# A change to a kernel

A Trainium2 kernel in Tile for eight cores. Each change is traced through the code before it is run; then its result is given, and at the end why.

## The inputs

From the reference program:

~~~python
kernel_name = 'mk_seq_preln_d2_jaxref_r8_d79041'
~~~

The reference program's inputs, by name, type and shape, before any split over the cores:

~~~text
L0_attn_x: bfloat16 [1, 2048, 128]
L0_attn_Wq: bfloat16 [128, 128]
L0_attn_Wk: bfloat16 [128, 128]
L0_attn_Wv: bfloat16 [128, 128]
L0_attn_Wo: bfloat16 [128, 128]
L0_ffn_router_w: bfloat16 [8, 128]
L0_ffn_gate_w: bfloat16 [8, 352, 128]
L0_ffn_up_w: bfloat16 [8, 352, 128]
L0_ffn_down_w: bfloat16 [8, 128, 352]
L1_attn_w_qkv: bfloat16 [128, 3072]
L1_attn_w_conv: bfloat16 [16, 1, 13, 1]
L1_attn_w_fc: bfloat16 [1024, 128]
L1_attn_b_fc: bfloat16 [128]
L1_ffn_gate_w: bfloat16 [8, 128]
L1_ffn_wg: bfloat16 [8, 64, 128]
L1_ffn_wu: bfloat16 [8, 64, 128]
L1_ffn_wd: bfloat16 [8, 128, 64]
L1_ffn_sg: bfloat16 [64, 128]
L1_ffn_su: bfloat16 [64, 128]
L1_ffn_sd: bfloat16 [128, 64]
~~~

## The kernel

This version passes the check below. Parts that the changes do not touch are left out, as marked.

~~~python
import numpy as np
import ml_dtypes
import concourse.bass as bass
from concourse import mybir
BF = mybir.dt.bfloat16
FH = mybir.dt.float16
F32 = mybir.dt.float32
ACT = mybir.ActivationFunctionType
ALU = mybir.AluOpType
AX = mybir.AxisListType
LNEXP = "natural_log_exp_and_others"
GROUPS = [list(range(8))]
CORES = ("core_a", "core_b", "hbm")
NEG = -30000.0
def input_shard_spec():
    return {
        "L0_ffn_gate_w": (CORES, None, None),
        "L0_ffn_up_w": (CORES, None, None),
        "L0_ffn_down_w": (CORES, None, None),
        "L1_attn_w_fc": (CORES, None),
        "L1_ffn_wg": (CORES, None, None),
        "L1_ffn_wu": (CORES, None, None),
        "L1_ffn_wd": (CORES, None, None),
    }
def _slopes():
    return np.power(2.0, -8.0 * np.linspace(0.0, 1.0, 16)).astype(np.float32)
def _tables():
# ... lines 28 to 31 left out
    kc[..., 5] = 1.0
    pos = (128 * np.arange(3)[None, :] + np.arange(128)[:, None] - 192).astype(np.float32)
    al = -pos[:, :, None] * sl[None, None, :]
    hi = al.astype(b).astype(np.float32)
    mid = (al - hi).astype(b).astype(np.float32)
    lo = (al - hi - mid).astype(b).astype(np.float32)
    kc[..., 1], kc[..., 2], kc[..., 3] = hi, mid, lo
    i = np.arange(128)
    a, j = i[:, None] % 32, np.arange(32)[None, :]
    msk = np.concatenate([np.where(j >= a, 0.0, NEG), np.where(j < a, 0.0, NEG)], axis=1)
    k, q = i[:, None], i[None, :]
    tri = np.concatenate([np.where(k >= q, 0.0, NEG), np.where(k < q, 0.0, NEG)], axis=1)
    win = np.concatenate([np.where(k >= q, 2.0, 0.0), np.where(k < q, 2.0, 0.0)], axis=1)
    cb = np.concatenate([kc.reshape(128, 384), msk, tri], axis=1)
    selm = np.zeros((128, 2, 16), np.float32)
    for r in range(6):
# ... lines 48 to 56 left out
    for p in range(8):
        for m in range(128):
# ... lines 59 to 61 left out
            if side == 1 and p < 7 and row < 6:
                rs[p, row, 1, m] = 1.0
    ch = np.concatenate([win, selm.reshape(128, 32)], axis=1)
    return cb, ch, vt, rs.reshape(8, 16, 256)
def kernel(tc, ins, outs):
    nc = tc.nc
    out = outs[0]
    V, S, G, T = nc.vector, nc.scalar, nc.gpsimd, nc.tensor
# ... lines 70 to 74 left out
    vpad = nc.dram_tensor("vpad_scratch", [2368], FH)
    ET = mybir.EngineType
    with tc.sbuf_pool(name="sb", bufs=1) as sb, tc.psum_pool(name="ps", bufs=1) as pp, tc.manual_schedule(
        engines={ET.PE, ET.Activation, ET.DVE, ET.Pool}
    ):
        def ps(shape, dt=F32, tag="ps", bufs=6, name="pst"):
            return pp.tile(shape, dt, tag=tag, bufs=bufs, name=name)
        def acc(shape, dt=F32, name="acc"):
            return pp.tile(shape, dt, tag="acc", bufs=2, name=name)
        def st(shape, dt, name):
            return sb.tile(shape, dt, name=name)
        def rt(shape, dt, tag, bufs):
            return sb.tile(shape, dt, name=tag, tag=tag, bufs=bufs)
        def mm(o, l, r, start=True, stop=True):
            T.matmul(o, lhsT=l, rhs=r, start=start, stop=stop, skip_group_check=True)
        pid = nc.sync.partition_id()
        pidg = G.partition_id()
        x3 = st([128, 3, 128], BF, "x3")
        xin = ins["L0_attn_x"]
        wl0 = st([128, 4, 128], BF, "wl0")
        for i, n in enumerate(("Wq", "Wk", "Wv")):
            S.dma_start(out=wl0[:, i, :], in_=ins["L0_attn_" + n][:, :])
        cb = st([128, 704], BF, "cb")
        S.dma_start(out=cb[:], in_=cb_d[:, :])
        nc.sync.dma_start(out=x3[:, 0:2, :], in_=xin[0, bass.ds(pid * 256, 256), :].rearrange("(t p) c -> p t c", p=128))
        nc.sync.dma_start(out=x3[:, 2, :], in_=xin[0, bass.ds((pid * 256 + 256) % 2048, 128), :])
        kconst = cb[:, 0:384].rearrange("p (c h e) -> p c h e", c=3, h=16)
# ... lines 102 to 116 left out
        nc.sync.dma_start(out=vt[:], in_=vt_d[bass.ds(pid, 1), :, :].rearrange("o p t -> (o p) t"))
        nc.sync.dma_start(out=wl0[:, 3, :], in_=ins["L0_attn_Wo"][:, :])
        qkvw = st([128, 3, 128], BF, "qkvw")
        nc.sync.dma_start(
# ... lines 121 to 138 left out
        nc.sync.dma_start(out=rselh[:], in_=rs_d[bass.ds(pid, 1), :, :].rearrange("o p t -> (o p) t"))
        bfc = st([128, 128], BF, "bfc")
        nc.sync.dma_start(out=bfc[:], in_=ins["L1_attn_b_fc"][:].unsqueeze(0).broadcast_to((128, 128)))
        S.preload_act_table_set(LNEXP)
        identf = st([128, 128], F32, "identf")
        G.memset(identf[:], 1.0)
        G.affine_select(out=identf[:], in_=identf[:], pattern=[[1, 128]], compare_op=ALU.is_equal, fill=0.0, base=0, channel_multiplier=-1)
        ident = st([128, 128], BF, "ident")
        V.tensor_copy(ident[:], identf[:])
        zer = st([128, 512], BF, "zer")
        V.memset(zer[:], 0.0)
        cen_t = st([128, 128], BF, "cen")
        V.tensor_scalar(cen_t[:], identf[:], -1.0 / 128, None, op0=ALU.add)
        cen = cen_t[:]
        identh = st([128, 128], FH, "identh")
        V.tensor_copy(identh[:], identf[:])
        mT = st([128, 256], BF, "mT")
        V.memset(mT[:], 0.0)
        mhalf = st([128, 1], F32, "mhalf")
        V.memset(mhalf[:], -0.5)
        epsc = st([128, 1], F32, "epsc")
        V.memset(epsc[:], 1e-5)
        qk = st([128, 3, 32, 32], BF, "qk")
        qp = qk[:, :, 0:16, :]
        kp = qk[:, :, 16:32, :]
        V.memset(qk[:, 0:2, 0:16, 24:32], 0.0)
        V.memset(qk[:, 0:2, 0:16, 25:29], 1.0)
        vaug = st([128, 3, 16, 17], FH, "vaug")
        V.memset(vaug[:, :, :, 16:17], 1.0)
        onesh = st([128, 4, 64], FH, "onesh")
        th = st([128, 16, 12], FH, "th")
# ... lines 170 to 184 left out
        for t in range(13):
            if t == 6:
                G.tensor_scalar(vph[:, t : t + 1], wcv[:, 12 - t : 13 - t], 1.0, None, op0=ALU.add)
            else:
                G.tensor_copy(vph[:, t : t + 1], wcv[:, 12 - t : 13 - t])
        nc.sync.dma_start(out=vpad[0:127].unsqueeze(0), in_=vz[0:1, 0:127])
        nc.sync.dma_start(out=vpad[127:2367].rearrange("(h n) -> h n", h=16), in_=vph[:, 0:140])
        band = st([128, 16, 140], FH, "band")
# ... lines 193 to 222 left out
        ) as cc:
            def allgather(k, dst, src):
                inc = cc.remote_dma_broadcast_einops(dst[:], src[:], remote_sem=cc.sems[k], repeat="R p f -> S p R f")
                cc.wait_inc(cc.sems[k], inc, acquire=[dst[:]])
            def run(tasks):
                for t in tasks:
                    t()
            def warm(n, t=None):
                w_ = ps([128, 512], name="warm") if t is None else t
                w2 = w_[:] if len(w_.shape) == 2 else w_[:].rearrange("p a b -> p (a b)")
                for _ in range(n):
                    mm(w2, ident[:, 0 : w_.shape[0]], zer[:, 0 : w2.shape[1]])
            qkvT = st([128, 3, 128], BF, "qkvT")
            fown = st([128, 2, 128], FH, "fown")
            shT = st([128, 2, 128], BF, "shT")
            rwT = st([128, 16], F32, "rwT")
            rwb = st([128, 16], BF, "rwb")
            wr0 = st([128, 8], F32, "wr0")
            xTf = st([128, 256], F32, "xTf")
            woT = st([128, 128], F32, "woT")
            bt = {}
            def b_gu_t(t, n):
                tp = ps([128, 352], BF, name="tp")
                for j in range(4):
                    T.transpose(tp[:, 88 * j : 88 * j + 88], t[:, j, :], ident[0:88, 0:88])
                bt[n] = tp
            def b_gu_c(n, o):
                S.copy(wa_own[:, o : o + 352], bt[n][:])
            def b_down_t():
                tp = ps([128, 3, 128], BF, name="tp")
                for j in range(3):
                    m = 96 if j == 2 else 128
                    T.transpose(tp[0:m, j, :], down_own[:, 128 * j : 128 * j + m], ident[:])
                bt["d"] = tp
            def b_down_c():
                tp = bt["d"]
                S.copy(wa_own[:, 704:960], tp[:, 0:2, :].rearrange("p a b -> p (a b)"))
                S.copy(wa_own[0:96, 960:1088], tp[0:96, 2, :])
                allgather(0, wa, wa_own)
            def b_qkvT():
                tp = ps([128, 4, 128], BF, name="tp")
                for i in range(3):
                    T.transpose(tp[:, i, :], qkvw[:, i, :], ident[:])
                T.transpose(tp[:, 3, :], wl0[:, 3, :], ident[:])
                S.copy(qkvT[:], tp[:, 0:3, :])
                S.copy(woT[:], tp[:, 3, :])
            def b_m():
                for hp in range(2):
                    m_ps = ps([128, 256], name="m_ps")
                    r = slice(64 * hp, 64 * hp + 64)
                    mm(m_ps[:, 0:128], qkvT[r, 0, :], qkvT[r, 1, :], start=True)
                    mm(m_ps[:, 128:256], qkvT[r, 1, :], qkvT[r, 0, :], start=False)
                    S.activation(wb_own[:, 256 * hp : 256 * hp + 256], m_ps[:], ACT.Copy, scale=0.125)
                allgather(1, wb, wb_own)
            def b_f():
                for hp in range(2):
                    f_ps = ps([128, 128], name="f_ps")
                    r = slice(64 * hp, 64 * hp + 64)
                    mm(f_ps[:], qkvT[r, 2, :], wfc[r, :])
                    S.copy(fown[:, hp, :], f_ps[:])
            def b_wc():
                tp = ps([128, 4, 128], BF, name="tp")
                T.transpose(tp[:, 0, :], f1w[:], ident[:])
                T.transpose(tp[:, 1, :], shw[:], ident[:])
                T.transpose(tp[0:64, 2, :], wds[:, 0, :], ident[:])
                T.transpose(tp[64:128, 2, :], wds[:, 0, :], ident[:])
                T.transpose(tp[0:64, 3, :], wds[:, 1, :], ident[:])
                f1T = st([128, 256], BF, "f1T")
                S.copy(f1T[:], tp[:, 0:2, :].rearrange("p a b -> p (a b)"))
                S.copy(wc_own[:, 128:256], tp[:, 2, :])
                S.copy(shT[0:64, 1, :], tp[0:64, 3, :])
                bt["f1T"] = f1T
            def b_wc2():
                f1T = bt["f1T"]
                c_ps = ps([128, 256], name="cen_ps")
                mm(c_ps[:], cen, f1T[:])
                S.copy(wc_own[:, 0:128], c_ps[:, 0:128])
                S.copy(shT[:, 0, :], c_ps[:, 128:256])
                allgather(2, wc, wc_own)
            def b_rw():
                tp = ps([128, 16], BF, name="tp")
                T.transpose(tp[:], rw[:], ident[0:16, 0:16])
                S.copy(rwb[:], tp[:])
            def b_rw2():
                c_ps = ps([128, 16], name="rw_ps")
                mm(c_ps[:], cen, rwb[:])
                S.copy(rwT[:], c_ps[:])
                o_ps = ps([128, 8], name="wr_ps")
                mm(o_ps[:], wof[:], rwT[:, 0:8])
                S.copy(wr0[:], o_ps[:])
                S.copy(xTf[:], xTb[:, 0:2, :].rearrange("p a b -> p (a b)"))
            def b_th():
                th_ps = ps([128, 16, 12], name="th_ps")
                mm(th_ps[:, :, 0:6], rselh[:, 0:128], band[0:16, :, 128:134])
                mm(th_ps[:, :, 6:12], rselh[:, 128:256], band[0:16, :, 122:128])
                for g in range(4):
                    S.copy(th[32 * g : 32 * g + 32, 4 * g : 4 * g + 4, :], th_ps[32 * g : 32 * g + 32, 4 * g : 4 * g + 4, :])
            def ln_stats(a, name):
                mv = st([128, 2], F32, name + "_mv")
                bs = st([128, 6], F32, name + "_bs")
                V.bn_stats(bs[:], a)
                V.bn_aggr(mv[:], bs[:])
                ve = st([128, 1], F32, name + "_ve")
                V.tensor_scalar(ve[:], mv[:, 1:2], 1e-5, None, op0=ALU.add)
                rstd = st([128, 1], F32, name + "_rstd")
                G.tensor_tensor(rstd[:], ve[:], mhalf[:], op=ALU.pow)
                return mv, rstd
            warm(6)
            G.tensor_copy(wof[:], wl0[:, 3, :])
            w_ps = ps([128, 384], BF, name="w_ps")
            for i in range(3):
                T.transpose(w_ps[:, 128 * i : 128 * i + 128], wl0[:, i, :], ident[:])
            wT = st([128, 384], BF, "wT")
            V.tensor_copy(wT[:], w_ps[:])
            wc_ps = ps([128, 384], name="wc_ps")
            mm(wc_ps[:], cen, wT[:])
            wch = st([128, 384], BF, "wch")
            S.copy(wch[:], wc_ps[:])
            x_ps = ps([128, 3, 128], BF, name="x_ps")
            for c in range(3):
                T.transpose(x_ps[:, c, :], x3[:, c, :], ident[:])
            xTb = st([128, 3, 128], BF, "xTb")
            V.tensor_copy(xTb[:], x_ps[:])
            wcl = st([128, 384], BF, "wcl")
            V.tensor_tensor(wcl[:], wc_ps[:], wch[:], op=ALU.subtract)
            mv0 = st([128, 3, 2], F32, "mv0")
            for c in range(3):
                bs = st([128, 6], F32, f"bs0_{c}")
                V.bn_stats(bs[:], x3[:, c, :])
                V.bn_aggr(mv0[:, c, :], bs[:])
            thr = st([128, 3], F32, "thr")
            V.tensor_scalar(thr[:], mv0[:, :, 1], 1e-5, 1e-12, op0=ALU.add, op1=ALU.mult)
            V.tensor_scalar(qk[:, 2, 16:32, 28], qk[:, 2, 16:32, 24], vt[:, 1:2], None, op0=ALU.mult)
            r_pss = []
            for c in range(3):
                r_ps = ps([128, 48, 8], name="r_ps")
                r_pss.append(r_ps)
            for w_, st_ in ((wch, True), (wcl, False)):
                for c in range(3):
                    mm(r_pss[c][:].rearrange("p a b -> p (a b)"), xTb[:, c, :], w_[:], start=st_, stop=not st_)
            kT = st([128, 4, 3, 128], BF, "kT")
            qT1 = st([128, 2, 4, 128], BF, "qT1")
            qT2 = st([128, 2, 4, 128], BF, "qT2")
            sq, ss, sc, qh = [st([128, 3, 32, 8], F32, "sq"), st([128, 3, 32], F32, "ss"), st([128, 3, 32], F32, "sc"), st([128, 3, 32, 8], F32, "qh")]
            def tr4(src, dst, eng):
                tp = ps([128, 4, 128], BF, name="tp")
                for g in range(4):
                    T.transpose(tp[:, g, :], src[:, 4 * g : 4 * g + 4, :], ident[:])
                (S.copy if eng is S else V.tensor_copy)(dst, tp[:])
            b_gu_t(gown, "g")
            b_gu_t(uown, "u")
            warm(4)
            for c in range(3):
                S.activation(sq[:, c], r_pss[c][:, 0:32, :], ACT.Square)
            b_gu_c("g", 0)
            b_gu_c("u", 352)
            b_down_t()
            warm(4)
            def q_ss(c):
                V.tensor_reduce(ss[:, c], sq[:, c], axis=AX.X, op=ALU.add)
                V.tensor_scalar(ss[:, c], ss[:, c], thr[:, c : c + 1], None, op0=ALU.max)
            def q_sc(lo, hi):
                S.activation(sc[:, lo:hi], ss[:, lo:hi], ACT.Ln)
                S.activation(sc[:, lo:hi], sc[:, lo:hi], ACT.Exp, scale=-0.5)
            def q_qh(c):
                V.tensor_tensor(qh[:, c], r_pss[c][:, 0:32, :], sc[:, c].unsqueeze(2).broadcast_to((128, 32, 8)), op=ALU.mult)
                S.copy(qk[:, c, :, 0:8], qh[:, c])
            def q_lo(c):
                G.tensor_copy(kp[:, c, :, 8:16], qk[:, c, 16:32, 0:8])
                if c < 2:
                    G.tensor_copy(qp[:, c, :, 16:24], qk[:, c, 0:16, 0:8])
                V.tensor_tensor(kp[:, c, :, 16:24], qh[:, c, 16:32, :], kp[:, c, :, 0:8], op=ALU.subtract)
                if c < 2:
                    V.tensor_tensor(qp[:, c, :, 8:16], qh[:, c, 0:16, :], qp[:, c, :, 0:8], op=ALU.subtract)
            ln0 = st([128, 3], F32, "ln0")
            rstd0 = st([128, 3], F32, "rstd0")
            q_ss(0)
            q_ss(1)
            q_sc(0, 2)
            q_qh(0)
            q_qh(1)
            q_ss(2)
            S.activation(ln0[:], mv0[:, :, 1], ACT.Ln, bias=epsc[:])
            S.activation(rstd0[:], ln0[:], ACT.Exp, scale=-0.5)
            q_lo(0)
            q_lo(1)
            q_sc(2, 3)
            tr4(kp[:, 0], kT[:, :, 0, :], S)
            tr4(qp[:, 0], qT1[:, 0], V)
            tr4(kp[:, 1], kT[:, :, 1, :], V)
            q_qh(2)
            for c in range(3):
                S.activation(vaug[:, c, :, 0:8], r_pss[c][:, 32:48, :], ACT.Copy, scale=rstd0[:, c : c + 1])
            q_lo(2)
            for c in range(3):
                V.scalar_tensor_tensor(vaug[:, c, :, 8:16], in0=r_pss[c][:, 32:48, :], scalar=rstd0[:, c : c + 1], in1=vaug[:, c, :, 0:8], op0=ALU.mult, op1=ALU.subtract)
            b_down_c()
            nm = st([128, 2, 16], F32, "nm")
            mts = {}
            def max_mm(c, g2, hp):
                tiles = mts[c, g2, hp] = []
                for hh in (2 * hp, 2 * hp + 1):
                    s_ps = ps([128, 2, 160], name="s_ps")
                    edge = bass.AP(tensor=s_ps[:].tensor, offset=s_ps[:].offset, ap=[s_ps[:].ap[0], [160, 2], [128, 2], [1, 32]])
                    mm(edge, ident[:], msk64.unsqueeze(1).broadcast_to((128, 2, 2, 32)), stop=False)
                    tiles.append((hh, s_ps))
                for gi in range(2):
                    g = 2 * g2 + gi
                    for I in range(4):
                        for hh, s_ps in tiles:
                            r = slice(32 * hh, 32 * hh + 32)
                            keys = kT[r, g, c : c + 2, :].rearrange("p a b -> p (a b)")
                            T.matmul(
                                s_ps[32 * I : 32 * I + 32, gi, :], lhsT=qT1[r, c, g, 32 * I : 32 * I + 32], rhs=keys[:, 32 * I : 32 * I + 160],
                                start=False, stop=(gi == 1), skip_group_check=True, tile_position=(32 * hh, 32 * I),
                            )
            def max_red(c, g2, hp):
                for hh, s_ps in mts[c, g2, hp]:
                    h0 = 8 * g2 + hh
                    V.tensor_reduce(nm[:, c, h0 : h0 + 5 : 4], s_ps[:], axis=AX.X, op=ALU.max, negate=True)
            def max_fin(c, g2):
                v_ = slice(8 * g2, 8 * g2 + 8)
                V.tensor_copy(qp[:, c, v_, 24], nm[:, c, v_])
                V.tensor_tensor(qp[:, c, v_, 29], nm[:, c, v_], qp[:, c, v_, 24], op=ALU.subtract)
            def tr2(c, g2, eng):
                tp = ps([128, 2, 128], BF, name="tp")
                for k in range(2):
                    g = 2 * g2 + k
                    T.transpose(tp[:, k, :], qp[:, c, 4 * g : 4 * g + 4, :], ident[:])
                (S.copy if eng is S else V.tensor_copy)(qT2[:, c, 2 * g2 : 2 * g2 + 2, :], tp[:])
            o_pss = [acc([128, 16, 17], name=f"o_ps{c}") for c in range(2)]
            pend = []
            vms = []
            def vmask(n):
                for _ in range(n):
                    pT, pe = vms.pop(0)
                    V.tensor_tensor(pT[:], pe[:], win.unsqueeze(1).broadcast_to((128, 2, 2, 128)), op=ALU.min)
            def st_pair(c, g2, hp, engs=None):
                tiles = []
                late = g2 == 1 or hp == 1
                for hh in (2 * hp, 2 * hp + 1):
                    s_ps = ps([128, 2, 2, 128], name="st_ps")
                    if not late:
                        mm(s_ps[:], ident[:], tri.unsqueeze(1).broadcast_to((128, 2, 2, 128)), stop=False)
                    tiles.append((hh, s_ps))
                for gi in range(2):
                    g = 2 * g2 + gi
                    for seg in range(2):
                        for hh, s_ps in tiles:
                            r = slice(32 * hh, 32 * hh + 32)
                            mm(s_ps[:, gi, seg, :], kT[r, g, c + seg, :], qT2[r, c, g, :], start=(late and gi == 0 and seg == 0), stop=(gi == 1))
                for k, (hh, s_ps) in enumerate(tiles):
                    pT = rt([128, 2, 2, 128], FH, "pT", 12)
                    if late:
                        pe = rt([128, 2, 2, 128], FH, "pe", 5) if g2 == 1 else rt([128, 2, 2, 128], F32, "pe32", 4)
                        S.activation(pe[:], s_ps[:], ACT.Exp)
                    else:
                        S.activation(pT[:], s_ps[:], ACT.Exp)
                    eng = (engs or (G, V))[k] if g2 == 1 else G
                    if not late:
                        pass
                    elif eng is G:
                        G.affine_select(out=pT[:, :, 0, :], in_=pe[:, :, 0, :], pattern=[[0, 2], [-1, 128]], compare_op=ALU.is_ge, fill=0.0, base=0, channel_multiplier=1)
                        G.affine_select(out=pT[:, :, 1, :], in_=pe[:, :, 1, :], pattern=[[0, 2], [1, 128]], compare_op=ALU.is_ge, fill=0.0, base=-1, channel_multiplier=-1)
                    else:
                        vms.append((pT, pe))
                    pend.append((c, g2, hh, pT))
            seen = set()
            def pv(n):
                for _ in range(n):
                    c, g2, hh, pT = pend.pop(0)
                    for gi in range(2):
                        h = 4 * (2 * g2 + gi) + hh
                        for seg in range(2):
                            mm(o_pss[c][:, h, :], pT[:, gi, seg, :], vaug[:, c + seg, h, :], start=c not in seen, stop=True)
                            seen.add(c)
            def mx(c, g2, hp):
                max_mm(c, g2, hp)
                max_red(c, g2, hp)
            mx(0, 0, 0)
            tr4(kp[:, 2], kT[:, :, 2, :], S)
            mx(0, 0, 1)
            max_fin(0, 0)
            tr4(qp[:, 1], qT1[:, 1], S)
            mx(0, 1, 0)
            tr2(0, 0, S)
            mx(0, 1, 1)
            max_fin(0, 1)
            st_pair(0, 0, 0)
            tr2(0, 1, V)
            mx(1, 0, 0)
            st_pair(0, 0, 1)
            mx(1, 0, 1)
            max_fin(1, 0)
            st_pair(0, 1, 0)
            b_rw()
            tr2(1, 0, V)
            mx(1, 1, 0)
            st_pair(0, 1, 1)
            vmask(1)
            mx(1, 1, 1)
            max_fin(1, 1)
            pv(2)
            st_pair(1, 0, 0)
            vmask(1)
            tr2(1, 1, V)
            b_rw2()
            pv(2)
            st_pair(1, 0, 1)
            pv(4)
            x1 = st([128, 2, 128], F32, "x1")
            xn2 = st([128, 2, 128], BF, "xn2")
            xb = st([128, 2, 128], BF, "xb")
            msk = st([128, 2, 8], BF, "msk")
            def post(c):
                o_ps = o_pss[c]
                cs = slice(128 * c, 128 * c + 128)
                rden = st([128, 16], F32, f"rden{c}")
                V.reciprocal(rden[:], o_ps[:, :, 16])
                oh = st([128, 16, 8], F32, f"oh{c}")
                S.copy(oh[:], o_ps[:, :, 0:8])
                of = st([128, 16, 8], F32, f"of{c}")
                V.tensor_tensor(of[:], oh[:], o_ps[:, :, 8:16], op=ALU.add)
                V.tensor_tensor(of[:], of[:], rden[:].unsqueeze(2).broadcast_to((128, 16, 8)), op=ALU.mult)
                yield
                oT_ps = ps([128, 128], name="oT_ps")
                warm(12, oT_ps)
                T.transpose(oT_ps[:], of[:].rearrange("p a b -> p (a b)"), identf[:])
                oT = st([128, 128], F32, f"oT{c}")
                V.tensor_copy(oT[:], oT_ps[:])
                yield
                l_ps = ps([128, 8], name="l_ps")
                mm(l_ps[:], xTf[:, cs], rwT[:, 0:8], stop=False)
                a_ps = ps([128, 128], name="a_ps")
                warm(4, a_ps)
                mm(a_ps[:], oT[:], woT[:])
                mm(l_ps[:], oT[:], wr0[:], start=False)
                V.tensor_tensor(x1[:, c, :], a_ps[:], x3[:, c, :], op=ALU.add)
                mv, rstd = ln_stats(x1[:, c, :], f"ln2{c}")
                lmax = st([128, 1], F32, f"lmax{c}")
                V.tensor_reduce(lmax[:], l_ps[:], axis=AX.X, op=ALU.max)
                V.tensor_scalar(msk[:, c, :], l_ps[:], lmax[:], None, op0=ALU.is_equal)
                yield
                mT_ps = ps([8, 128], BF, name="mT_ps")
                T.transpose(mT_ps[:], msk[:, c, :], ident[:])
                V.tensor_copy(mT[0:8, cs], mT_ps[:])
                V.tensor_scalar(xn2[:, c, :], x1[:, c, :], mv[:, 0:1], rstd[:], op0=ALU.subtract, op1=ALU.mult)
                yield
                t_ps = ps([128, 128], BF, name="t_ps")
                T.transpose(t_ps[:], xn2[:, c, :], ident[:])
                V.tensor_copy(xb[:, c, :], t_ps[:])
                yield
            p0 = post(0)
            next(p0)
            st_pair(1, 1, 0)
            next(p0)
            b_qkvT()
            vmask(1)
            next(p0)
            st_pair(1, 1, 1)
            b_m()
            pv(4)
            next(p0)
            vmask(1)
            pv(2)
            next(p0)
            b_wc()
            pv(2)
            b_f()
            b_wc2()
            xm = st([128, 2, 8, 128], BF, "xm")
            xmm = st([128, 2, 8, 128], BF, "xmm")
            y_pss = []
            quads = []
            for e4 in range(2):
                quads.append(([(e, j) for e in (4 * e4, 4 * e4 + 1) for j in range(2)], 128))
                quads.append(([(e, j) for e in (4 * e4 + 2, 4 * e4 + 3) for j in range(2)], 128))
                quads.append(([(e, 2) for e in range(4 * e4, 4 * e4 + 4)], 96))
            work = [(c, u, m) for c in range(2) for u, m in quads]
            gs, hbs = {}, {}
            def gmm(i):
                c, units, m = work[i]
                g_ps = ps([128, 4, 128], name="g_ps")
                for k, (e, j) in enumerate(units):
                    mm(g_ps[0:m, k, :], wa[:, e, 128 * j : 128 * j + m], xb[:, c, :], start=(k == 0))
                sg = rt([128, 4, 128], BF, "sg", 4)
                S.activation(sg[0:m], g_ps[0:m], ACT.Silu)
                gs[i] = sg
            def umm(i):
                c, units, m = work[i]
                u_ps = ps([128, 4, 128], name="u_ps")
                for k, (e, j) in enumerate(units):
                    mm(u_ps[0:m, k, :], wa[:, e, 352 + 128 * j : 352 + 128 * j + m], xm[:, c, e, :], start=(k == 0))
                hb = rt([128, 4, 128], BF, "hb", 5)
                V.tensor_tensor(hb[0:m], u_ps[0:m], gs[i][0:m], op=ALU.mult)
                hbs[i] = hb
            def down(i):
                c, units, m = work[i]
                if i % 6 == 0:
                    y_pss.append(acc([128, 128], name="y_ps"))
                for k, (e, j) in enumerate(units):
                    mm(
                        y_pss[c][:], hbs[i][0:m, k, :], wa[0:m, e, 704 + 128 * j : 832 + 128 * j],
                        start=(i % 6 == 0 and k == 0), stop=(i % 6 == 5 and k == 3),
                    )
            def xmask(c, e4):
                b_ps = ps([128, 4, 128], name="b_ps")
                for k in range(4):
                    mm(b_ps[:, k, :], sel0[:, 4 * e4 + k, :], mT[:, 128 * c : 128 * c + 128], start=(k == 0))
                S.copy(xmm[:, c, 4 * e4 : 4 * e4 + 4, :], b_ps[:])
            def xmul(c, e4):
                v_ = slice(4 * e4, 4 * e4 + 4)
                V.tensor_tensor(xm[:, c, v_, :], xmm[:, c, v_, :], xb[:, c, :].unsqueeze(1).broadcast_to((128, 4, 128)), op=ALU.mult)
            p1 = post(1)
            next(p1)
            S.preload_act_table(ACT.Silu)
            next(p1)
            next(p1)
            xmask(0, 0)
            xmask(0, 1)
            warm(2)
            gmm(0)
            next(p1)
            xmul(0, 0)
            gmm(1)
            next(p1)
            xmul(0, 1)
            umm(0)
# ... lines 651 to 669 left out
            def post2a(c):
                V.tensor_tensor(x2[:, c, :], y_pss[c][:], x1[:, c, :], op=ALU.add)
                sts.append(ln_stats(x2[:, c, :], f"l1{c}"))
            def post2b(c):
                mv, rstd = sts[c]
                V.tensor_scalar(xna[:, c, 0:128], x2[:, c, :], mv[:, 0:1], rstd[:], op0=ALU.subtract, op1=ALU.mult)
            for i in range(4, 12):
                gmm(i)
# ... lines 678 to 692 left out
            wt = acc([128, 512], name="wt")
            warm(6, wt)
            mm(e_ps[:], xna[:, 0, 0:128], selm[:, 0:16], start=True, stop=False)
            mm(e_ps[:], xna[:, 1, 0:128], selm[:, 16:32], start=False, stop=True)
            V.tensor_copy(xe_own[:], e_ps[:])
            allgather(3, xT, xe_own)
            G.tensor_tensor(x2b[:], x2[:], bfc[:].unsqueeze(1).broadcast_to((128, 2, 128)), op=ALU.add)
            xt_ps = ps([128, 2, 128], FH, name="xt_ps")
            xr_ps = ps([128, 2, 128], name="xr_ps")
# ... lines 702 to 705 left out
            S.copy(xrT[:], xr_ps[:])
            warm(4, wt)
            xl = xT[:, :, 12:16]
            ko_ps = ps([128, 2, 32], name="ko_ps")
            for hp in range(2):
                mm(ko_ps[:, hp, :], wb_own[:, 256 * hp + 128 : 256 * hp + 256], xl)
            xlc = st([128, 32], FH, "xlc")
            V.tensor_copy(xlc[:].rearrange("p (a b) -> p a b", a=8), xl)
# ... lines 714 to 723 left out
            KT = st([128, 16, 32], FH, "KT")
# ... lines 725 to 729 left out
            QT = st([128, 512], FH, "QT")
            S.copy(QT[:], q_ps[:].rearrange("p a b -> p (a b)"))
            KTf = KT[:].rearrange("p a b -> p (a b)")
            s2o = ps([64, 32], name="s2o")
            for hp in range(2):
                mm(s2o[32 * hp : 32 * hp + 32, :], xlc[:], ko[:, hp, :])
            s2 = ps([128, 4, 32], name="s2")
            for hh in range(4):
# ... lines 738 to 741 left out
            def s1_mm(c):
                s1 = ps([128, 16, 32], name="s1")
                mm(s1[:].rearrange("p a b -> p (a b)"), xrT[:, c, :], KTf)
                s1s[c] = s1
            def s1_max(c):
                m1 = st([128, 16], F32, f"m1_{c}")
                V.tensor_reduce(m1[:], s1s[c][:], axis=AX.X, op=ALU.max)
                d1s[c] = m1
            def s1_sub(c):
                t1 = st([128, 16, 32], F32, f"t1_{c}")
                V.tensor_tensor(t1[:], s1s[c][:], d1s[c][:].unsqueeze(2).broadcast_to((128, 16, 32)), op=ALU.subtract)
                t1s[c] = t1
            def s1_nmax(c):
                m1 = st([128, 16], F32, f"m1_{c}")
                V.tensor_reduce(m1[:], s1s[c][:], axis=AX.X, op=ALU.max, negate=True)
                d1s[c] = (m1, st([128, 16, 32], F32, f"t1_{c}"), st([128, 16], F32, f"d1c_{c}"))
            def s1_expa(c, lo, hi):
                m1, t1, d1_ = d1s[c]
                for h in range(lo, hi):
                    S.activation(t1[:, h, :], s1s[c][:, h, :], ACT.Exp, bias=m1[:, h : h + 1], accum_out=d1_[:, h : h + 1])
            def s1_nrm(c):
                m1, t1, d1_ = d1s[c]
                V.reciprocal(d1_[:], d1_[:])
                G.tensor_tensor(a1[:, c], t1[:], d1_[:].unsqueeze(2).broadcast_to((128, 16, 32)), op=ALU.mult)
            def s1_exp(c):
                S.activation(t1s[c][:], t1s[c][:], ACT.Exp)
            def s1_sum(c):
                d1_ = st([128, 16], F32, f"d1c_{c}")
                V.tensor_reduce(d1_[:], t1s[c][:], axis=AX.X, op=ALU.add)
                V.reciprocal(d1_[:], d1_[:])
                G.tensor_tensor(a1[:, c], t1s[c][:], d1_[:].unsqueeze(2).broadcast_to((128, 16, 32)), op=ALU.mult)
            th1 = st([128, 4, 32], F32, "th1")
            a1h = st([128, 4, 32], FH, "a1h")
            def sh_mm():
                s1 = ps([128, 4, 32], name="s1h")
                for g in range(4):
                    mm(s1[32 * g : 32 * g + 32].rearrange("p a b -> p (a b)"), xh[:].rearrange("p a b -> p (a b)"), KTf[:, 128 * g : 128 * g + 128])
                s1s[2] = s1
            def sh_max():
                m1 = st([128, 4], F32, "m1_2")
                V.tensor_reduce(m1[:], s1s[2][:], axis=AX.X, op=ALU.max)
                d1s[2] = m1
            def sh_exp():
                V.tensor_tensor(th1[:], s1s[2][:], d1s[2][:].unsqueeze(2).broadcast_to((128, 4, 32)), op=ALU.subtract)
                S.activation(th1[:], th1[:], ACT.Exp)
            def sh_sum():
                d1_ = st([128, 4], F32, "d1c_2")
                V.tensor_reduce(d1_[:], th1[:], axis=AX.X, op=ALU.add)
                d1s[2] = d1_
            def sh_nrm():
                V.reciprocal(d1s[2][:], d1s[2][:])
                G.tensor_tensor(a1h[:], th1[:], d1s[2][:].unsqueeze(2).broadcast_to((128, 4, 32)), op=ALU.mult)
            nm3 = st([128, 4], F32, "nm3")
            p3 = st([128, 4, 256], FH, "p3")
            p3T = st([128, 2, 512], FH, "p3T")
            s3s = []
            def s3_mm():
                for g2 in range(2):
                    s3 = ps([128, 2, 256], name="s3")
                    for k in range(2):
                        g = 2 * g2 + k
                        mm(s3[:, k, :], QT[:, 128 * g : 128 * g + 128], xnT[:])
                    s3s.append(s3)
            def s3_max(g2):
                V.tensor_reduce(nm3[:, 2 * g2 : 2 * g2 + 2], s3s[g2][:], axis=AX.X, op=ALU.max, negate=True)
                for k in range(2):
                    g = 2 * g2 + k
                    S.activation(p3[:, g, :], s3s[g2][:, k, :], ACT.Exp, bias=nm3[:, g : g + 1])
            def s3_tr(g2):
                tp = ps([128, 2, 256], FH, name="tp")
                for c in range(2):
                    for k in range(2):
                        T.transpose(tp[:, c, 128 * k : 128 * k + 128], p3[:, 2 * g2 + k, 128 * c : 128 * c + 128], identh[:])
                S.copy(p3T[:, :, 256 * g2 : 256 * g2 + 256], tp[:])
            def s3_u(g2):
                u3 = ps([128, 2, 130], name="u3")
                for s_ in range(2):
                    for c in range(2):
                        mm(u3[:, s_, :], p3T[:, c, 256 * g2 + 128 * s_ : 256 * g2 + 128 * s_ + 128], xna[:, c, 0:130], start=(s_ == 0 and c == 0), stop=(c == 1))
                for k in range(2):
                    S.copy(a2a_oh[:, 4 * g2 + k : 4 * g2 + k + 3 : 2, 0:130], u3[64 * k : 64 * k + 64])
            def s3_mx():
                mm_ps = ps([64, 4, 2], name="mm_ps")
                mm(mm_ps[:, :, 0], identf[:, 0:64], nm3[:])
                mm(mm_ps[:, :, 1], identf[:, 64:128], nm3[:])
                S.copy(a2a_own[:, :, 65], mm_ps[:].rearrange("p a b -> p (a b)"))
            def s3_send():
                inc = cc.remote_dma_broadcast_einops(a2a[:], a2a_own[:], remote_sem=cc.sems[4], rearrange="R p S f -> S p R f")
                cc.wait_inc(cc.sems[4], inc, acquire=[a2a[:]])
            s3_mm()
            s1_mm(0)
            nmo = st([64, 1], F32, "nmo")
            V.tensor_reduce(nmo[:], s2o[:], axis=AX.X, op=ALU.max, negate=True)
            eo = st([64, 32], F32, "eo")
            so = st([64, 1], F32, "so")
            S.activation(eo[:], s2o[:], ACT.Exp, bias=nmo[:], accum_out=so[:])
            m2 = st([128, 4], F32, "m2")
            V.tensor_reduce(m2[:], s2[:], axis=AX.X, op=ALU.max)
            e2t = st([128, 4, 32], F32, "e2t")
            e2h = st([128, 4, 32], FH, "e2h")
            V.tensor_tensor(e2t[:], s2[:], m2[:].unsqueeze(2).broadcast_to((128, 4, 32)), op=ALU.subtract)
            S.activation(e2t[:], e2t[:], ACT.Exp)
            ro = st([64, 1], F32, "ro")
            V.reciprocal(ro[:], so[:])
            for hp in range(2):
                r = slice(32 * hp, 32 * hp + 32)
                V.tensor_scalar(abd[r, r], eo[r, :], ro[r, 0:1], None, op0=ALU.mult)
            at_ps = ps([64, 64], name="at_ps")
            T.transpose(at_ps[:], abd[:], identf[0:64, 0:64])
# ... lines 851 to 854 left out
            sm2 = st([128, 4], F32, "sm2")
            V.tensor_reduce(sm2[:], e2t[:], axis=AX.X, op=ALU.add)
            V.reciprocal(sm2[:], sm2[:])
            V.tensor_tensor(e2h[:], e2t[:], sm2[:].unsqueeze(2).broadcast_to((128, 4, 32)), op=ALU.mult)
# ... lines 859 to 869 left out
            def pinv():
                X = st([64, 128], F32, "X0")
                V.tensor_scalar(X[:, 64:128], abd[:], cinv[:, 0:1], None, op0=ALU.mult)
                V.tensor_scalar(X[:, 0:64], y0_ps[:], cinv[:, 0:1], -4.0, op0=ALU.mult, op1=ALU.mult)
                for it in range(6):
# ... lines 875 to 880 left out
                    B = st([64, 128], F32, f"B_{it}")
# ... lines 882 to 884 left out
                    D = st([64, 128], F32, f"D_{it}")
# ... lines 886 to 889 left out
                    X = Xn
# ... lines 891 to 893 left out
            def conv_main(g2):
                c_ps = ps([128, 2, 256], name="c_ps")
                c_pss.append(c_ps)
                for gi in range(2):
                    for hh in range(4):
                        h = 4 * (2 * g2 + gi) + hh
                        o_ = c_ps[32 * hh : 32 * hh + 32, gi, :]
                        mm(o_[:, 0:134], a1[:, 0, h, :], band[:, h, 6:140], start=(gi == 0), stop=False)
                        mm(o_[:, 122:256], a1[:, 1, h, :], band[:, h, 0:134], start=False, stop=False)
            def conv_halo(g2):
                for gi in range(2):
                    for hh in range(4):
                        h = 4 * (2 * g2 + gi) + hh
                        o_ = c_pss[g2][32 * hh : 32 * hh + 32, gi, :]
                        mm(o_[:, 0:6], a1h[:, hh, :], th[:, h, 0:6], start=False, stop=False)
                        mm(o_[:, 250:256], a1h[:, hh, :], th[:, h, 6:12], start=False, stop=(gi == 1))
                (V.tensor_copy if g2 else S.copy)(acT[:, 2 * g2 : 2 * g2 + 2, :], c_pss[g2][:])
# ... lines 911 to 914 left out
            def comb_w():
                mx = st([64, 1], F32, "mx")
                V.tensor_reduce(mx[:], a2a[:, :, 65], axis=AX.X, op=ALU.min)
                S.activation(wr[:], a2a[:, :, 65], ACT.Exp, bias=mx[:], scale=-1.0)
                G.tensor_tensor(dw[:], identf[0:64, 0:64].unsqueeze(1).broadcast_to((64, 8, 64)), wr[:].unsqueeze(2).broadcast_to((64, 8, 64)), op=ALU.mult)
            def comb(lo, hi):
                if lo == 0:
                    ucs.append(ps([64, 129], name="uc"))
                for r_ in range(lo, hi):
                    mm(ucs[0][:], dw[:, r_, :], a2a_h[:, r_, 0:129], start=(r_ == 0), stop=(r_ == 7))
            def comb_u():
                rl = st([64, 1], F32, "rl")
                V.reciprocal(rl[:], ucs[0][:, 128:129])
                V.tensor_scalar(un[:], ucs[0][:, 0:128], rl[:, 0:1], None, op0=ALU.mult)
            L = lambda f, *a: (lambda: f(*a))
            W = lambda n: L(warm, n, wt)
            xxT = acc([128, 256], name="xxT")
            yas = []
            def xxi(c):
                mm(xxT[:, 128 * c : 128 * c + 128], x2b[:, c, :], identf[:], start=(c == 0), stop=False)
            def yai(c, k):
                if k == 0:
                    yas.append(ps([128, 128], name="ya_ps"))
                mm(yas[c][:], perm[:, k, c, :], x2b[:, k, :], start=(k == 0), stop=False)
# ... lines 939 to 973 left out
            def ya(c):
                for r_ in range(8):
                    mm(yas[c][:], aT[:, r_ // 2, c, :], gall[:, r_, :], start=False, stop=(r_ == 7))
# ... lines 977 to 1071 left out
~~~

## The check

Each version is built for the chip and then run in the instruction-level simulator with its race detector on. The run must end, and the outputs must be finite and agree with the reference within bounds. A version can fail by a data race, a semaphore race, a deadlock, NaN or inf, wrong values, a read of memory that it has not written, or a refusal by the build. The simulator fills memory that was never written with NaN and refuses most reads of bytes that still belong to an earlier tile. Tile gives a tile its slot at its first write; tiles of one tag take their slots in the order in which the code first writes them, while other ready work may be reordered; a deadlock over slots is found when the kernel is built.

## Change 1, to the kernel above

~~~diff
--- before.py
+++ after.py
@@ -89,6 +89,8 @@
             T.matmul(o, lhsT=l, rhs=r, start=start, stop=stop, skip_group_check=True)
         pid = nc.sync.partition_id()
         pidg = G.partition_id()
+        zer = st([128, 512], BF, "zer")
+        V.memset(zer[:], 0.0)
         x3 = st([128, 3, 128], BF, "x3")
         xin = ins["L0_attn_x"]
         wl0 = st([128, 4, 128], BF, "wl0")
@@ -145,8 +147,6 @@
         G.affine_select(out=identf[:], in_=identf[:], pattern=[[1, 128]], compare_op=ALU.is_equal, fill=0.0, base=0, channel_multiplier=-1)
         ident = st([128, 128], BF, "ident")
         V.tensor_copy(ident[:], identf[:])
-        zer = st([128, 512], BF, "zer")
-        V.memset(zer[:], 0.0)
         cen_t = st([128, 128], BF, "cen")
         V.tensor_scalar(cen_t[:], identf[:], -1.0 / 128, None, op0=ALU.add)
         cen = cen_t[:]
@@ -231,7 +231,7 @@
                 w_ = ps([128, 512], name="warm") if t is None else t
                 w2 = w_[:] if len(w_.shape) == 2 else w_[:].rearrange("p a b -> p (a b)")
                 for _ in range(n):
-                    mm(w2, ident[:, 0 : w_.shape[0]], zer[:, 0 : w2.shape[1]])
+                    mm(w2, zer[:, 0 : w_.shape[0]], zer[:, 0 : w2.shape[1]])
             qkvT = st([128, 3, 128], BF, "qkvT")
             fown = st([128, 2, 128], FH, "fown")
             shT = st([128, 2, 128], BF, "shT")
@@ -307,6 +307,7 @@
                 c_ps = ps([128, 16], name="rw_ps")
                 mm(c_ps[:], cen, rwb[:])
                 S.copy(rwT[:], c_ps[:])
+            def b_rw3():
                 o_ps = ps([128, 8], name="wr_ps")
                 mm(o_ps[:], wof[:], rwT[:, 0:8])
                 S.copy(wr0[:], o_ps[:])
@@ -327,7 +328,7 @@
                 rstd = st([128, 1], F32, name + "_rstd")
                 G.tensor_tensor(rstd[:], ve[:], mhalf[:], op=ALU.pow)
                 return mv, rstd
-            warm(6)
+            warm(8)
             G.tensor_copy(wof[:], wl0[:, 3, :])
             w_ps = ps([128, 384], BF, name="w_ps")
             for i in range(3):
@@ -346,12 +347,14 @@
             wcl = st([128, 384], BF, "wcl")
             V.tensor_tensor(wcl[:], wc_ps[:], wch[:], op=ALU.subtract)
             mv0 = st([128, 3, 2], F32, "mv0")
-            for c in range(3):
+            thr = st([128, 3], F32, "thr")
+            def q_st(c):
                 bs = st([128, 6], F32, f"bs0_{c}")
                 V.bn_stats(bs[:], x3[:, c, :])
                 V.bn_aggr(mv0[:, c, :], bs[:])
-            thr = st([128, 3], F32, "thr")
-            V.tensor_scalar(thr[:], mv0[:, :, 1], 1e-5, 1e-12, op0=ALU.add, op1=ALU.mult)
+            q_st(0)
+            q_st(1)
+            V.tensor_scalar(thr[:, 0:2], mv0[:, 0:2, 1], 1e-5, 1e-12, op0=ALU.add, op1=ALU.mult)
             V.tensor_scalar(qk[:, 2, 16:32, 28], qk[:, 2, 16:32, 24], vt[:, 1:2], None, op0=ALU.mult)
             r_pss = []
             for c in range(3):
@@ -378,9 +381,9 @@
             b_gu_c("u", 352)
             b_down_t()
             warm(4)
-            def q_ss(c):
-                V.tensor_reduce(ss[:, c], sq[:, c], axis=AX.X, op=ALU.add)
-                V.tensor_scalar(ss[:, c], ss[:, c], thr[:, c : c + 1], None, op0=ALU.max)
+            def q_ss(lo, hi):
+                V.tensor_reduce(ss[:, lo:hi], sq[:, lo:hi], axis=AX.X, op=ALU.add)
+                V.tensor_tensor(ss[:, lo:hi], ss[:, lo:hi], thr[:, lo:hi].unsqueeze(2).broadcast_to((128, hi - lo, 32)), op=ALU.max)
             def q_sc(lo, hi):
                 S.activation(sc[:, lo:hi], ss[:, lo:hi], ACT.Ln)
                 S.activation(sc[:, lo:hi], sc[:, lo:hi], ACT.Exp, scale=-0.5)
@@ -396,27 +399,36 @@
                     V.tensor_tensor(qp[:, c, :, 8:16], qh[:, c, 0:16, :], qp[:, c, :, 0:8], op=ALU.subtract)
             ln0 = st([128, 3], F32, "ln0")
             rstd0 = st([128, 3], F32, "rstd0")
-            q_ss(0)
-            q_ss(1)
+            def vlo(c):
+                V.scalar_tensor_tensor(vaug[:, c, :, 8:16], in0=r_pss[c][:, 32:48, :], scalar=rstd0[:, c : c + 1], in1=vaug[:, c, :, 0:8], op0=ALU.mult, op1=ALU.subtract)
+            def vhi(c):
+                S.activation(vaug[:, c, :, 0:8], r_pss[c][:, 32:48, :], ACT.Copy, scale=rstd0[:, c : c + 1])
+            q_ss(0, 2)
+            q_st(2)
+            V.tensor_scalar(thr[:, 2:3], mv0[:, 2:3, 1], 1e-5, 1e-12, op0=ALU.add, op1=ALU.mult)
+            S.activation(ln0[:], mv0[:, :, 1], ACT.Ln, bias=epsc[:])
+            S.activation(rstd0[:], ln0[:], ACT.Exp, scale=-0.5)
             q_sc(0, 2)
             q_qh(0)
             q_qh(1)
-            q_ss(2)
-            S.activation(ln0[:], mv0[:, :, 1], ACT.Ln, bias=epsc[:])
-            S.activation(rstd0[:], ln0[:], ACT.Exp, scale=-0.5)
+            q_ss(2, 3)
             q_lo(0)
+            vhi(0)
             q_lo(1)
+            vhi(1)
             q_sc(2, 3)
+            b_down_c()
             tr4(kp[:, 0], kT[:, :, 0, :], S)
             tr4(qp[:, 0], qT1[:, 0], V)
             tr4(kp[:, 1], kT[:, :, 1, :], V)
+            b_rw()
+            vlo(0)
+            vlo(1)
             q_qh(2)
-            for c in range(3):
-                S.activation(vaug[:, c, :, 0:8], r_pss[c][:, 32:48, :], ACT.Copy, scale=rstd0[:, c : c + 1])
+            vhi(2)
             q_lo(2)
-            for c in range(3):
-                V.scalar_tensor_tensor(vaug[:, c, :, 8:16], in0=r_pss[c][:, 32:48, :], scalar=rstd0[:, c : c + 1], in1=vaug[:, c, :, 0:8], op0=ALU.mult, op1=ALU.subtract)
-            b_down_c()
+            vlo(2)
+            warm(2)
             nm = st([128, 2, 16], F32, "nm")
             mts = {}
             def max_mm(c, g2, hp):
@@ -457,14 +469,20 @@
                 for _ in range(n):
                     pT, pe = vms.pop(0)
                     V.tensor_tensor(pT[:], pe[:], win.unsqueeze(1).broadcast_to((128, 2, 2, 128)), op=ALU.min)
-            def st_pair(c, g2, hp, engs=None):
-                tiles = []
+            sts0 = {}
+            def st_a(c, g2, hp):
+                tiles = sts0[c, g2, hp] = []
                 late = g2 == 1 or hp == 1
                 for hh in (2 * hp, 2 * hp + 1):
                     s_ps = ps([128, 2, 2, 128], name="st_ps")
                     if not late:
                         mm(s_ps[:], ident[:], tri.unsqueeze(1).broadcast_to((128, 2, 2, 128)), stop=False)
                     tiles.append((hh, s_ps))
+            def st_pair(c, g2, hp, engs=None):
+                late = g2 == 1 or hp == 1
+                if (c, g2, hp) not in sts0:
+                    st_a(c, g2, hp)
+                tiles = sts0[c, g2, hp]
                 for gi in range(2):
                     g = 2 * g2 + gi
                     for seg in range(2):
@@ -499,37 +517,46 @@
             def mx(c, g2, hp):
                 max_mm(c, g2, hp)
                 max_red(c, g2, hp)
+            WO = lambda n: warm(n, o_pss[1])
             mx(0, 0, 0)
-            tr4(kp[:, 2], kT[:, :, 2, :], S)
+            WO(2)
             mx(0, 0, 1)
             max_fin(0, 0)
+            tr4(kp[:, 2], kT[:, :, 2, :], S)
             tr4(qp[:, 1], qT1[:, 1], S)
             mx(0, 1, 0)
+            WO(2)
+            st_a(0, 0, 0)
             tr2(0, 0, S)
+            st_pair(0, 0, 0)
             mx(0, 1, 1)
             max_fin(0, 1)
-            st_pair(0, 0, 0)
+            b_rw2()
+            st_pair(0, 0, 1)
+            WO(2)
             tr2(0, 1, V)
             mx(1, 0, 0)
-            st_pair(0, 0, 1)
+            st_pair(0, 1, 0)
+            WO(2)
             mx(1, 0, 1)
             max_fin(1, 0)
-            st_pair(0, 1, 0)
-            b_rw()
+            b_rw3()
+            st_pair(0, 1, 1)
+            vmask(1)
+            pv(2)
+            WO(2)
             tr2(1, 0, V)
             mx(1, 1, 0)
-            st_pair(0, 1, 1)
             vmask(1)
+            st_a(1, 0, 0)
+            st_pair(1, 0, 0)
             mx(1, 1, 1)
             max_fin(1, 1)
             pv(2)
-            st_pair(1, 0, 0)
-            vmask(1)
-            tr2(1, 1, V)
-            b_rw2()
-            pv(2)
+            WO(2)
             st_pair(1, 0, 1)
             pv(4)
+            WO(2)
             x1 = st([128, 2, 128], F32, "x1")
             xn2 = st([128, 2, 128], BF, "xn2")
             xb = st([128, 2, 128], BF, "xb")
@@ -546,7 +573,7 @@
                 V.tensor_tensor(of[:], of[:], rden[:].unsqueeze(2).broadcast_to((128, 16, 8)), op=ALU.mult)
                 yield
                 oT_ps = ps([128, 128], name="oT_ps")
-                warm(12, oT_ps)
+                warm(2, oT_ps)
                 T.transpose(oT_ps[:], of[:].rearrange("p a b -> p (a b)"), identf[:])
                 oT = st([128, 128], F32, f"oT{c}")
                 V.tensor_copy(oT[:], oT_ps[:])
@@ -554,7 +581,6 @@
                 l_ps = ps([128, 8], name="l_ps")
                 mm(l_ps[:], xTf[:, cs], rwT[:, 0:8], stop=False)
                 a_ps = ps([128, 128], name="a_ps")
-                warm(4, a_ps)
                 mm(a_ps[:], oT[:], woT[:])
                 mm(l_ps[:], oT[:], wr0[:], start=False)
                 V.tensor_tensor(x1[:, c, :], a_ps[:], x3[:, c, :], op=ALU.add)
@@ -574,20 +600,21 @@
                 yield
             p0 = post(0)
             next(p0)
+            tr2(1, 1, V)
             st_pair(1, 1, 0)
             next(p0)
-            b_qkvT()
-            vmask(1)
-            next(p0)
             st_pair(1, 1, 1)
-            b_m()
             pv(4)
             next(p0)
             vmask(1)
+            b_qkvT()
+            next(p0)
             pv(2)
+            vmask(1)
+            b_wc()
             next(p0)
-            b_wc()
             pv(2)
+            b_m()
             b_f()
             b_wc2()
             xm = st([128, 2, 8, 128], BF, "xm")
~~~

### Trace

**Step 1. Hunks, in order.**
- `zer` and its `V.memset` move ahead of `x3`; same tile, [128, 512] BF.
- `warm` takes `zer[:, 0 : w_.shape[0]]` as lhsT in place of `ident`.
- `b_rw2` is cut in two; `b_rw3` holds `o_ps`, `wr0`, `xTf`.
- `warm(6)` becomes `warm(8)`.
- Statistics become `q_st(c)`; `thr` is written as columns 0:2, later 2:3.
- `q_ss(lo, hi)` works over several chunks, with `thr` broadcast.
- `ln0`/`rstd0`, the `vaug` writes (`vhi`, `vlo`), `b_down_c` and `b_rw` move; `warm(2)` is added.
- `st_a` is split out of `st_pair`, with dict `sts0`.
- `WO` writes `o_pss[1]` (tag "acc"); the mx/tr2/st_pair/pv/vmask order changes.
- `post`: `warm(12, oT_ps)` becomes 2, and `warm(4, a_ps)` goes.
- `tr2(1, 1, V)`, `b_qkvT`, `b_wc` and `b_m` move around the `next(p0)` calls.

**Step 2. `zer` as both operands.** Is it written before use? `V.memset(zer[:], 0.0)` is traced before every `warm`, so the read has a tracked writer. lhsT is [128, 128] for 128-partition tiles, rhs up to 512 columns. Each product is 0, as with `ident`. `oT_ps` gets 128 columns and `wt` 512. The operands are legal SBUF bf16 for the PE.

**Step 3. Statistics.** Could `ln0` read an unwritten `mv0[:, 2, :]`? `q_st(2)` is traced before `S.activation(ln0[:], mv0[:, :, 1], ...)`, so it is written. `q_ss(0, 2)` needs `thr` 0:2, written after `q_st(1)`; `q_ss(2, 3)` needs 2:3, written just after `q_st(2)`. Shapes: `sq[:, 0:2]` is [128, 2, 32, 8] and reduces over X to [128, 2, 32]; `thr[:, 0:2].unsqueeze(2)` broadcasts to (128, 2, 32). The max acts on the same numbers as the old scalar form. Both SBUF inputs start at partition 0, so the different-quadrant hang that the Trainium skill's VectorE page describes is not met.

**Step 4. `vaug`.** `vlo(c)` reads `vaug[:, c, :, 0:8]`, which `vhi(c)` writes. Order: vhi(0), vhi(1), then vlo(0), vlo(1), then vhi(2), vlo(2). `rstd0` precedes all of them. Column 16 comes from the early memset. Every `pv` comes later, including chunk c + seg = 2.

**Step 5. `b_down_c` and `b_rw`.** `bt["d"]` exists from `b_down_t`. `allgather(0, wa, wa_own)` is sent earlier. Does the moved stretch touch `wa` or `wa_own`? The tr4, q_qh, q_lo and vlo lines do not. Gathers stay in the order 0, 1, 2 (`b_down_c`, `b_m`, `b_wc2`), each on its own `cc.sems[k]`. The initialisation of `wa_own` and `cc` is left out and unaltered. `rwb` (b_rw) precedes `b_rw2`; `rwT` (b_rw2) precedes `b_rw3`; `wr0` and `xTf` precede `post(0)`, their first reader.

**Step 6. Tag "ps", 6 slots.** Can an allocation wait on an instruction that is traced later? Count the tiles whose last reader is still to come in code order.
- At `b_gu_t(uown)`: r0, r1, r2, g held, u the fifth; `warm(4)` the sixth and unread.
- At `b_down_t`: g and u already copied; r0–r2, d; `warm(4)` makes five.
- At the first tr4: d was drained by `b_down_c`, leaving r0–r2 plus one.
- At `b_rw`: r0–r2 plus tp. Copies of the three earlier tp tiles stand earlier in code; the ScalarE one waits on `q_sc(2, 3)`, fed by `q_ss(2, 3)`, which needs no later PE work.
- At `tr2(0, 0, S)`: the two `st_a` tiles plus tp make three.
- In `post`: `l_ps` and `a_ps`, both consumed before the yield.
No count passes six, and each release depends only on earlier code. No cycle forms.

**Step 7. `WO` on `o_pss[1]`.** `o_pss[1]` is 16 × 17 = 272 fp32, 1088 bytes, inside one bank; `zer` supplies 272 columns. Could a `WO` erase a partial sum? A start matmul clears the bits of the whole bank on the quadrants it writes, and overwrites. `pend` in order: eight entries of c = 0, two each for (0,0,0), (0,0,1), (0,1,0), (0,1,1), then eight of c = 1. Pops before the last `WO(2)`: 2 + 2 + 4 = 8, all c = 0, all into `o_pss[0]`. The first c = 1 pop is `pv(4)` after `st_pair(1, 1, 1)`, past every `WO`. Its first matmul has `start=c not in seen`, true, so it clears the bits and overwrites h = 0; the other heads find clear bits and overwrite. The Trainium skill's PSUM page states that behaviour for `first_mm`. The zeros do not survive.

**Step 8. Tag "acc", 2 slots.** `o_pss[1]` is now written first. The two tiles still take the two slots. The next, `y_ps`, comes in `down`, whose call is in left-out lines; `o_pss[0]`'s last reads are in `post(0)`'s first step and `o_pss[1]`'s in `post(1)`'s, both before `gmm(0)`, whose result `down(0)` needs through `umm(0)`. Whichever slot is taken, its release is earlier in code.

**Step 9. Masks against `pv`.** Each g2 = 1 pair appends one entry to `vms`. vmask 1 serves (0,1,0), vmask 2 serves (0,1,1); both precede `pv(4)` for those pairs. vmask 3 serves (1,1,0), before its `pv(2)`; vmask 4 serves (1,1,1), before the last `pv(2)`. No `pop(0)` meets an empty list. "pT" has 12 slots: the thirteenth tile arrives at (1,1,0), when all eight c = 0 tiles have been read by earlier code. "pe" has 5: the first four are drained by then. "pe32" uses four of four.

**Step 10. `qT2`, `kT`, `nm`.** `tr2(0, 0)` follows `max_fin(0, 0)`; `tr2(0, 1)` follows `max_fin(0, 1)`; `tr2(1, 0)` follows `max_fin(1, 0)`; `tr2(1, 1)` follows `max_fin(1, 1)`. Each `st_pair` follows its `tr2`, the (1,1) pairs included. `mx(1, 0, 0)` needs kT chunk 2 and `qT1[:, 1]`; `tr4(kp[:, 2], ...)` and `tr4(qp[:, 1], ...)` stand before `mx(0, 1, 0)`. `qT1[:, 1]` is taken before `max_fin(1, 0)` alters column 24.

**Step 11. `st_a`.** Does an early open group go wrong? For (0,0,0) the `tri` matmul starts its own tile; `tr2` uses another bank; the scores then use `start=False` because `late` is false. In the late pairs `st_a` writes nothing and the first score matmul starts.

**Step 12. Tail.** `next(p0)` occurs five times for five yields. `b_qkvT` precedes `b_m` and `b_f`; `b_wc` sets `bt["f1T"]` before `b_wc2`. All c = 1 `pv` calls precede `post(1)`.

**Step 13. Weighing.** No fault follows from the printed lines. The riskiest new access is the zero write to `o_pss[1]`, closed by `pend` holding eight c = 0 entries that exactly cover the pops before the last `WO`, and by `start=c not in seen`. The forecast is a pass, with the left-out `cc` and `down` lines as the remaining doubt.

Verdict before the run: it passes the check (chance of passing: 88 in 100).

### Result

The version read memory that it had not written, or went out of bounds.

~~~text
concourse.bass_interp.WorkerFailure: Worker process crashed during simulation: 1 (exit code 1), 2 (exit code 1), 3 (exit code 1), 4 (exit code 1), 5 (exit code 1), 6 (exit code 1), 7 (exit code 1), 8 (exit code 1)
Worker 1 raised RuntimeError: Attempt to read data for sbuf tensor woT_244 (id: 65) accessed memory that's uninitialized
(The other workers' errors are in this exception's `raised`, and on stderr.)
~~~

## Trying a fix

The message says that an instruction read the SBUF tensor `woT_244` before anything had written it. The only printed write of `woT` is `S.copy(woT[:], tp[:, 3, :])` in `b_qkvT`. Its printed reader is `mm(a_ps[:], oT[:], woT[:])` in `post`, after the second yield, so the third `next(p0)` issues it. Before the change `b_qkvT()` stood between the second and third `next(p0)`. The change moved it behind `pv(4)`, the third `next(p0)` and `vmask(1)`, so the read is traced before the write and has no writer to wait for. Step 12 compared `b_qkvT` only with `b_m` and `b_f`. A repair has to put the copy before that matmul. Placing the call directly before the third `next(p0)` does so and keeps the new order of `pv`, `b_wc` and `b_m`.

~~~diff
--- before.py
+++ after.py
@@ -606,7 +606,7 @@
             st_pair(1, 1, 1)
             pv(4)
+            b_qkvT()
             next(p0)
             vmask(1)
-            b_qkvT()
             next(p0)
             pv(2)
~~~

`woT` is now written before `post(0)` and `post(1)` read it, while `qkvT` still precedes `b_m` and `b_f`. `rwT`, `wr0` and `xTf` are also written before the third `next(p0)`. The moved call takes one "ps" tile, drained by its own two copies, before `l_ps` and `a_ps` are taken, so six slots suffice. The mask and `pv` counts stay unchanged. A second fault hidden behind this read, or one in left-out lines, remains possible but looks unlikely. Chance of passing: 90 in 100.

The patched version passed the check.

The run confirms that, with `b_qkvT()` directly before the third `next(p0)`, the whole change passes the check; the patched version was not run on a chip. The patch cures the fault, since the copy now precedes its reader. It gives up only the change's placing of that call after the third segment and `vmask(1)`. The call's former place, between the second and third `next(p0)`, would also put the copy first.

## Why change 1 failed

The rule that decides the case is that dependencies follow the order in which the code traces accesses. A read traced before any write has no writer to wait for, and the later copy waits for the read instead. That this is what happened to `woT` follows from the printed call order and the message.

A chip would be harmed (not run): SBUF would give whatever bytes lay there, so `a_ps` and `x1[:, 0, :]` would be wrong. The product in `post(1)`, traced after `b_qkvT()`, would read the written tile.

The trace in hindsight. Step 12 is the one that failed. It counted "`next(p0)` occurs five times for five yields" and checked that "`b_qkvT` precedes `b_m` and `b_f`", but never listed what `b_qkvT` writes. There are two outputs, `qkvT` and `woT`, and the second is read in `post`. Step 5 came close: it checked `wr0` and `xTf` ahead of `post(0)`, but not the `woT` operand two lines below `xTf`. Step 13's "No fault follows from the printed lines" is false in consequence.

Running the generator by hand would have shown it. The third `next(p0)` runs from the yield after `V.tensor_copy(oT[:], oT_ps[:])` to the one after the write of `msk[:, c, :]`, and the diff puts `b_qkvT()` below it.

The slot, pop and mask counts in steps 6, 7 and 9 do not touch this fault, and the patched version passed with the same pops and masks.

To carry over. When a change reorders helper calls around `next()` of a generator, list every tile each moved helper writes and find, segment by segment, the first read of each; for every tile that a moved helper or segment reads, find the write that must come before it.
